# A change to a kernel

A Trainium2 kernel in Tile for eight cores. Each change is traced through the code before it is run; then its result is given, and at the end why.

## The inputs

From the reference program:

~~~python
kernel_name = 'mk_hybrid_d1_jaxref_r8_004daf'
~~~

The reference program's inputs, by name, type and shape, before any split over the cores:

~~~text
L0_attn_a_x: bfloat16 [4, 1024, 256]
L0_attn_a_w_qkv: bfloat16 [256, 768]
L0_attn_a_w_out: bfloat16 [256, 256]
L0_attn_a_ln_scale: bfloat16 [16]
L0_attn_a_ln_bias: bfloat16 [16]
L0_attn_b_delta: bfloat16 [256, 16, 1]
L0_attn_b_alpha: bfloat16 [256, 16, 1]
L0_attn_b_beta: bfloat16 [256, 16, 1]
L0_attn_b_gamma: bfloat16 [256, 16]
L0_ffn_gate_w: bfloat16 [16, 256]
L0_ffn_w1: bfloat16 [16, 352, 256]
L0_ffn_w2: bfloat16 [16, 256, 176]
L0_ffn_shared_w1: bfloat16 [704, 256]
L0_ffn_shared_w2: bfloat16 [256, 352]
~~~

## The kernel

This version passes the check below.

~~~python
import ml_dtypes
import numpy as np
import concourse.bass as bass
import concourse.tile as tile
from concourse import mybir
F32 = mybir.dt.float32
BF16 = mybir.dt.bfloat16
ACT = mybir.ActivationFunctionType
ALU = mybir.AluOpType
AX = mybir.AxisListType
GROUPS = [list(range(8))]
EPS = 1e-5
def input_shard_spec():
    return {}
def _tables():
    i = np.arange(128)
    ident = np.eye(128)
    same = (i[:, None] // 16) == (i[None, :] // 16)
    cen = ident - same / 16.0
    blk = same / 16.0
    hsel = ((i[:, None] // 16) == np.arange(8)[None, :]) / 16.0
    rep = (i[:, None] == (i[None, :] % 16)).astype(np.float64)
    even = ((i // 16) % 2 == 0).astype(np.float64)[:, None]
    tri = (i[None, :] >= i[:, None]).astype(np.float64)
    small = np.concatenate([ident, cen, blk, rep, even, 1 - even, hsel, tri], axis=1)
    inv = 1.0 / 10000.0 ** (np.arange(0, 16, 2, dtype=np.float32) / np.float32(16))
    ang = np.arange(1024, dtype=np.float32)[None, :] * inv[i % 8][:, None].astype(np.float32)
    sign = np.where((i % 16) < 8, -1.0, 1.0)[:, None]
    rope = np.concatenate([np.cos(ang), np.sin(ang) * sign], axis=1)
    return small.astype(ml_dtypes.bfloat16), rope.astype(ml_dtypes.bfloat16)
def kernel(tc: tile.TileContext, ins: dict, outs: list) -> None:
    nc = tc.nc
    x_in = ins["L0_attn_a_x"]
    wqkv = ins["L0_attn_a_w_qkv"]
    wout_in = ins["L0_attn_a_w_out"]
    out = outs[0]
    small_np, rope_np = _tables()
    small_d = nc.inline_tensor(small_np, name="tbl_small")
    rope_d = nc.inline_tensor(rope_np, name="tbl_rope")
    pid = nc.sync.partition_id()
    bat = pid % 4
    hf = pid // 4
    from contextlib import ExitStack
    with ExitStack() as st:
        cst = st.enter_context(tc.tile_pool(name="cst", bufs=1))
        wk = st.enter_context(tc.tile_pool(name="wk", bufs=2))
        pl = st.enter_context(tc.tile_pool(name="pl", bufs=4))
        ps = st.enter_context(tc.tile_pool(name="ps", bufs=1, space=bass.MemoryType.PSUM))
        dr = st.enter_context(tc.tile_pool(name="dr", bufs=1, space=bass.MemoryType.DRAM))
        def psum(tag, shape, dt=F32):
            return ps.tile(shape, dt, tag=tag, bufs={"s": 2, "f": 1, "o": 2}[tag], name="ps_" + tag)
        NOSYNC = mybir.DependencyInfo(mybir.DependencyClass.NoSync, mybir.DependencyReason.DATA)
        def behind(inst, earlier):
            tc.add_manual_dep(inst.ins, earlier.ins.name, NOSYNC, reason="issue order")
            return inst
        last = {}
        xb = cst.tile([128, 8, 256], BF16, name="xb")
        xv = x_in.rearrange("b (t p) d -> b p t d", p=128)
        for h in range(2):
            nc.sync.dma_start(
                out=xb[:, 4 * h : 4 * h + 4, :],
                in_=xv[bass.ds(bat, 1), :, 4 * h : 4 * h + 4, :].rearrange("o p t d -> (o p) t d"),
            )
            if h == 0:
                wsl = cst.tile([128, 2, 3, 128], BF16, name="wsl")
                wv = wqkv.rearrange("(k p) (s f c) -> f k p s c", p=128, s=3, f=2)
                for k in range(2):
                    nc.sync.dma_start(
                        out=wsl[:, k, :, :],
                        in_=wv[bass.ds(hf, 1), k, :, :, :].rearrange("o p s c -> (o p) s c"),
                    )
        small = cst.tile([128, 650], BF16, name="small")
        nc.scalar.dma_start(out=small[:], in_=small_d[:, :])
        rope = cst.tile([128, 2, 1024], BF16, name="rope")
        rv_ = rope_d[:, :].rearrange("p (s n) -> p s n", s=2)
        for c in range(2):
            nc.scalar.dma_start(out=rope[:, :, 512 * c : 512 * c + 512], in_=rv_[:, :, 512 * c : 512 * c + 512])
        ident, cen, blk, rep = (small[:, 128 * j : 128 * j + 128] for j in range(4))
        hsel = small[:, 514:522]
        tri = small[:, 522:650]
        lnp = cst.tile([128, 2], BF16, name="lnp")
        nc.vector.memset(lnp[:], 0.0)
        nc.gpsimd.dma_start(out=lnp[0:16, 0:1], in_=ins["L0_attn_a_ln_scale"][:].unsqueeze(1))
        nc.gpsimd.dma_start(out=lnp[0:16, 1:2], in_=ins["L0_attn_a_ln_bias"][:].unsqueeze(1))
        epst = cst.tile([128, 1], F32, name="epst")
        nc.vector.memset(epst[:], EPS)
        mhalf = cst.tile([128, 2], F32, name="mhalf")
        nc.vector.memset(mhalf[:], -0.5)
        nc.scalar.preload_act_table(ACT.Sqrt)
        w1 = ins["L0_ffn_w1"].rearrange("e o h -> (e o) h")
        w1T = cst.tile([128, 2, 5632], BF16, name="w1T")
        sw1T = cst.tile([128, 2, 704], BF16, name="sw1T")
        gwT = cst.tile([128, 2, 16], BF16, name="gwT")
        w2f = wk.tile([128, 16, 2, 176], BF16, name="w2f", tag="wide", bufs=2)
        w2n = wk.tile([128, 2, 22, 128], BF16, name="w2n", tag="wide", bufs=2)
        w2T = cst.tile([128, 22, 256], BF16, name="w2T")
        sw2f = cst.tile([128, 2, 384], BF16, name="sw2f")
        sw2T = cst.tile([128, 3, 256], BF16, name="sw2T")
        w1R = cst.tile([128, 2, 2, 6, 128], BF16, name="w1R")
        wout = cst.tile([128, 2, 256], BF16, name="wout")
        xres = cst.tile([128, 2, 2, 256], BF16, name="xres")
        dab = cst.tile([128, 2, 4, 16], BF16, name="dab")
        def load_weights():
            nc.gpsimd.memset(sw2f[:, :, 352:384], 0.0)
            nc.sync.dma_start_transpose(out=gwT[:], in_=ins["L0_ffn_gate_w"][:, :])
            nc.sync.dma_start_transpose(out=sw1T[:], in_=ins["L0_ffn_shared_w1"][:, :])
            nc.sync.dma_start(out=w2f[:], in_=ins["L0_ffn_w2"].rearrange("e (p k) i -> p e k i", k=2))
            nc.sync.dma_start(
                out=sw2f[:, :, 0:352], in_=ins["L0_ffn_shared_w2"].rearrange("(p k) i -> p k i", k=2)
            )
            for q in range(4):
                nc.sync.dma_start_transpose(
                    out=w1T[:, :, 1408 * q : 1408 * q + 1408], in_=w1[1408 * q : 1408 * q + 1408, :]
                )
            for k in range(2):
                nc.gpsimd.tensor_copy(out=w2n[:, k, 0:16, :], in_=w2f[:, :, k, 0:128])
                for kk in range(2):
                    nc.gpsimd.tensor_copy(
                        out=w2n[:, k, 16 + 3 * kk : 19 + 3 * kk, :].rearrange("p s (e j) -> p s e j", e=8),
                        in_=w2f[:, 8 * kk : 8 * kk + 8, k, 128:176].rearrange("p e (s j) -> p s e j", s=3),
                    )
            for k in range(2):
                nc.sync.dma_start_transpose(
                    out=sw2T[:, :, 128 * k : 128 * k + 128], in_=sw2f[:, k, :]
                )
                nc.sync.dma_start_transpose(
                    out=w2T[:, :, 128 * k : 128 * k + 128],
                    in_=w2n[:, k, :, :].rearrange("p t c -> p (t c)"),
                )
            for a in range(2):
                for tt in range(2):
                    for bb in range(2):
                        nc.sync.dma_start(
                            out=xres[64 * bb : 64 * bb + 64, a, tt, :],
                            in_=x_in[2 * tt + bb, bass.ds(pid * 64 + 512 * a, 64), :],
                        )
            nc.sync.dma_start(out=wout[:], in_=wout_in.rearrange("(k p) e -> p k e", p=128))
            for j, nm in enumerate(("delta", "alpha", "beta")):
                nc.sync.dma_start(
                    out=dab[:, :, j, :], in_=ins["L0_attn_b_" + nm].rearrange("(k p) n o -> p k (n o)", p=128)
                )
            nc.sync.dma_start(
                out=dab[:, :, 3, :], in_=ins["L0_attn_b_gamma"].rearrange("(k p) n -> p k n", p=128)
            )
        def load_weights2():
            w1Tv = w1T[:].rearrange("p k (e o) -> p k e o", e=16)
            for k in range(2):
                for g in range(2):
                    for kk in range(2):
                        o = 176 * g + 128
                        behind(nc.gpsimd.tensor_copy(
                            out=w1R[:, k, g, 3 * kk : 3 * kk + 3, :].rearrange("p s (e j) -> p s e j", e=8),
                            in_=w1Tv[:, k, 8 * kk : 8 * kk + 8, o : o + 48].rearrange("p e (s j) -> p s e j", s=3),
                        ), last["sq1"])
                        yield
        def transposes_done():
            for d, src in (
                (0, w1T[:, 0, 0:5632:1408]), (4, w2T[:, 21, 0:256:128]), (6, sw2T[:, 2, 0:256:128]),
                (8, sw1T[:, 0, 0:1]), (9, gwT[:, 0, 0:1]),
            ):
                n = src.shape[1]
                behind(nc.gpsimd.tensor_copy(out=recv[0][:, 0, d : d + n], in_=src), last["sq1"])
        dg = cst.tile([128, 4, 2, 128], BF16, name="dg")
        def conv_kernel():
            sg2 = cst.tile([128, 2, 2, 16], F32, name="sg2")
            behind(nc.scalar.activation(out=sg2[:], in_=dab[:, :, 0:2, :], func=ACT.Tanh, scale=0.5), last["sil"])
            nc.gpsimd.tensor_scalar(out=sg2[:], in0=sg2[:], scalar1=0.5, scalar2=0.5, op0=ALU.mult, op1=ALU.add)
            pp = cst.tile([128, 2, 16], F32, name="pp")
            qq = cst.tile([128, 2, 16], F32, name="qq")
            ww = cst.tile([128, 4, 2, 16], F32, name="ww")
            nc.gpsimd.tensor_mul(out=pp[:], in0=sg2[:, :, 0, :], in1=sg2[:, :, 1, :])
            nc.gpsimd.tensor_scalar(out=qq[:], in0=pp[:], scalar1=-1.0, scalar2=1.0, op0=ALU.mult, op1=ALU.add)
            nc.gpsimd.tensor_mul(out=pp[:], in0=pp[:], in1=dab[:, :, 2, :])
            nc.gpsimd.tensor_mul(out=pp[:], in0=pp[:], in1=dab[:, :, 3, :])
            nc.gpsimd.tensor_scalar(out=ww[:, 0], in0=pp[:], scalar1=0.25, scalar2=None, op0=ALU.mult)
            for s in range(1, 4):
                nc.gpsimd.tensor_mul(out=ww[:, s], in0=ww[:, s - 1], in1=qq[:])
            yield
            kc = cst.tile([128, 4, 2], F32, name="kc")
            behind(nc.vector.reduce_sum(out=kc[:], in_=ww[:], axis=AX.X), last["up"])
            for s in range(4):
                for k in range(2):
                    nc.gpsimd.tensor_mul(
                        out=dg[:, s, k, :], in0=ident, in1=kc[:, s, k : k + 1].to_broadcast([128, 128])
                    )
        warm = cst.tile([128, 512], BF16, name="warm")
        wsw = cst.tile([128, 2, 2, 128], BF16, name="wsw")
        gb = cst.tile([128, 2], F32, name="gb")
        ceng = cst.tile([128, 128], BF16, name="ceng")
        xn = xb
        hmask = cst.tile([128, 8], F32, name="hmask")
        nc.vector.tensor_scalar(out=hmask[:], in0=hsel, scalar1=16.0, scalar2=None, op0=ALU.mult)
        xnT = cst.tile([128, 2, 1024], BF16, name="xnT")
        kT = cst.tile([128, 1024], BF16, name="kT")
        qT = cst.tile([128, 8, 1024], BF16, name="qT")
        vv = cst.tile([128, 8, 8, 17], BF16, name="vv")
        def prep_small():
            for k in range(2):
                sv = wsl[:, k, 0:2, :].rearrange("p s (h t j) -> p (s h) t j", t=2, j=8)
                dv = wsw[:, k, :, :].rearrange("p s (h t j) -> p (s h) t j", t=2, j=8)
                for t in range(2):
                    nc.gpsimd.tensor_copy(out=dv[:, :, t, :], in_=sv[:, :, 1 - t, :])
            nc.vector.memset(warm[:], 0.0)
            wp = psum("f", [128, 512])
            for _ in range(18):
                nc.tensor.matmul(wp[:], lhsT=warm[:, 0:128], rhs=warm[:], start=True, stop=True)
            lnb = cst.tile([128, 128], BF16, name="lnb")
            nc.gpsimd.tensor_copy(out=lnb[:], in_=lnp[:, 0:1].to_broadcast([128, 128]))
            gbp = psum("o", [128, 130])
            nc.tensor.matmul(gbp[:, 0:128], lhsT=lnb[:], rhs=rep, start=True, stop=True)
            nc.tensor.matmul(gbp[:, 128:130], lhsT=rep, rhs=lnp[:], start=True, stop=True)
            nc.scalar.copy(out=gb[:], in_=gbp[:, 128:130])
            nc.vector.tensor_mul(out=ceng[:], in0=gbp[:, 0:128], in1=cen)
        wrk = [cst.tile([128, 4, 8], F32, name=f"wrk{c}") for c in range(2)]
        qf, sq, pcs, pgs, t12s = {}, {}, {}, {}, {}
        def ln_in(c):
            mv = cst.tile([128, 4, 2], F32, name=f"mvA{c}")
            sd = cst.tile([128, 4], F32, name=f"sdA{c}")
            nb = cst.tile([128, 4], F32, name=f"nbA{c}")
            for t in range(4):
                bs = pl.tile([128, 6], F32, name="bs")
                st_ = nc.vector.bn_stats(out=bs[:], in_=xb[:, 4 * c + t, :])
                if c == 1:
                    behind(st_, last["xnT0"])
                last["stat"] = nc.vector.bn_aggr(out=mv[:, t, :], in_=bs[:])
            nc.scalar.activation(out=sd[:], in_=mv[:, :, 1], func=ACT.Sqrt, bias=epst[:])
            yield
            nc.vector.reciprocal(out=sd[:], in_=sd[:])
            if c == 0:
                nc.vector.scalar_tensor_tensor(
                    out=nb[:], in0=mv[:, :, 0], scalar=-1.0, in1=sd[:], op0=ALU.mult, op1=ALU.mult
                )
            for t in range(4):
                xt_ = xb[:, 4 * c + t, :]
                if c == 0 and t == 3:
                    nc.scalar.activation(
                        out=xt_, in_=xt_, func=ACT.Identity, scale=sd[:, t : t + 1], bias=nb[:, t : t + 1]
                    )
                else:
                    nc.vector.tensor_scalar(
                        out=xt_, in0=xt_, scalar1=mv[:, t, 0:1], scalar2=sd[:, t : t + 1],
                        op0=ALU.subtract, op1=ALU.mult,
                    )
        def tr_in(c):
            pt = psum("s" if c else "o", [128, 2, 512], BF16)
            for k in range(2):
                for t in range(4):
                    nc.tensor.transpose(
                        pt[:, k, 128 * t : 128 * t + 128], xn[:, 4 * c + t, 128 * k : 128 * k + 128], ident
                    )
            nc.scalar.copy(out=xnT[:, 0, 512 * c : 512 * c + 512], in_=pt[:, 0])
            last[f"xnT{c}"] = nc.vector.tensor_copy(out=xnT[:, 1, 512 * c : 512 * c + 512], in_=pt[:, 1])
        def proj(c, s):
            cs = slice(512 * c, 512 * c + 512)
            pab = psum("s" if c == 0 else "f", [128, 2, 512])
            for w, W in enumerate((wsl, wsw)):
                for k in range(2):
                    nc.tensor.matmul(pab[:, w, :], lhsT=W[:, k, s, :], rhs=xnT[:, k, cs], start=k == 0, stop=k == 1)
            t12 = wk.tile([128, 2, 512], BF16, name="t12")
            mul = nc.vector.tensor_mul(out=t12[:], in0=pab[:], in1=rope[:, :, cs])
            if c == 0 and s == 0:
                behind(mul, last["stat"])
            t12s[c, s] = t12
        def center(c, s, part):
            t12 = t12s[c, s]
            if (c, s) not in pcs:
                if c == 0 and s == 0:
                    pcs[c, s], pgs[c, s] = psum("s", [128, 512])[:], psum("f", [128, 512])[:]
                elif c == 0:
                    pcs[c, s], pgs[c, s] = psum("o", [128, 512])[:], psum("o", [128, 512])[:]
                else:
                    pcg = psum("f", [128, 2, 512])
                    pcs[c, s], pgs[c, s] = pcg[:, 0, :], pcg[:, 1, :]
            o_, m_ = (pcs[c, s], cen) if part == 0 else (pgs[c, s], ceng[:])
            nc.tensor.matmul(o_, lhsT=m_, rhs=t12[:, 0], start=True, stop=False)
            nc.tensor.matmul(o_, lhsT=m_, rhs=t12[:, 1], start=False, stop=True)
            if part == 0:
                sq[c, s] = wk.tile([128, 512], BF16, name="sq")
                nc.scalar.activation(out=sq[c, s][:], in_=o_, func=ACT.Square)
        def scale_qk(c, s):
            cs = slice(512 * c, 512 * c + 512)
            pc, q_ = pcs[c, s], sq[c, s]
            nc.tensor.matmul(pc, lhsT=blk, rhs=q_[:], start=True, stop=True)
            sig = wk.tile([128, 512], F32, name="sig")
            last[f"sqrt{c}"] = nc.scalar.activation(out=sig[:], in_=pc, func=ACT.Sqrt, bias=epst[:])
            if s == 1:
                dst = kT[:, cs]
            else:
                qfull = wk.tile([128, 512], BF16, name="qf")
                dst = qfull[:]
            nc.vector.scalar_tensor_tensor(
                out=dst, in0=sig[:], scalar=gb[:, 1:2], in1=pgs[c, s], op0=ALU.mult, op1=ALU.add
            )
            if s == 0:
                qf[c] = qfull
        def key_scale(c):
            hs = psum("o", [128, 32])
            for t in range(4):
                nc.tensor.matmul(
                    hs[:, 8 * t : 8 * t + 8], lhsT=sq[c, 1][:, 128 * t : 128 * t + 128], rhs=hsel,
                    start=True, stop=True,
                )
            wf = wrk[c][:].rearrange("p t h -> p (t h)")
            add_ = nc.vector.tensor_scalar(out=wf, in0=hs[:], scalar1=EPS, scalar2=None, op0=ALU.add)
            if c == 0:
                behind(add_, last["mask"])
            nc.vector.tensor_mul(out=wf, in0=wf, in1=wf)
            nc.vector.reciprocal(out=wf, in_=wf)
        def heads(c, G):
            for h in range(G, 8, 2):
                last["mask"] = nc.vector.tensor_scalar(
                    out=qT[:, h, 512 * c : 512 * c + 512], in0=qf[c][:], scalar1=hmask[:, h : h + 1],
                    scalar2=None, op0=ALU.mult,
                )
        def values(c):
            pv = psum("o", [128, 4, 8, 16])
            for t in range(4):
                for k in range(2):
                    nc.tensor.matmul(
                        pv[:, t].rearrange("p h d -> p (h d)"),
                        lhsT=xnT[:, k, 512 * c + 128 * t : 512 * c + 128 * t + 128],
                        rhs=wsl[:, k, 2, :], start=k == 0, stop=k == 1,
                    )
            nc.vector.tensor_mul(
                out=vv[:, 4 * c : 4 * c + 4, :, 0:16], in0=pv[:],
                in1=wrk[c][:].unsqueeze(3).to_broadcast([128, 4, 8, 16]),
            )
            nc.gpsimd.tensor_copy(out=vv[:, 4 * c : 4 * c + 4, :, 16], in_=wrk[c][:])
        def keep_warm(tag, n):
            wp = psum(tag, [128, 512])
            for _ in range(n):
                nc.tensor.matmul(wp[:], lhsT=warm[:, 0:128], rhs=warm[:], start=True, stop=True)
        def phase_a0():
            run(ln_in(0))
            tr_in(0)
            keep_warm("f", 4)
            ln1 = ln_in(1)
            run(ln1, 1)
            proj(0, 1)
            proj(0, 0)
            run(ln1)
            keep_warm("f", 3)
            center(0, 1, 0)
            center(0, 1, 1)
            center(0, 0, 0)
            scale_qk(0, 1)
            center(0, 0, 1)
            scale_qk(0, 0)
            heads(0, 0)
            tr_in(1)
            key_scale(0)
            keep_warm("s", 3)
        def phase_a1():
            proj(1, 0)
            yield
            values(0)
            with tc.high_priority():
                proj(1, 1)
            yield
            heads(0, 1)
            with tc.high_priority():
                center(1, 0, 1)
                center(1, 0, 0)
            yield
            scale_qk(1, 0)
            yield
            center(1, 1, 1)
            center(1, 1, 0)
            heads(1, 0)
            yield
            scale_qk(1, 1)
            key_scale(1)
            heads(1, 1)
            yield
            values(1)
            yield
        recv = [cst.tile([128, 8, 64], BF16, name=f"recv{a}") for a in range(2)]
        aosrc = [cst.tile([128, 512], BF16, name=f"aosrc{a}") for a in range(2)]
        recvF = [cst.tile([128, 8, 256], BF16, name=f"recvF{t}") for t in range(2)]
        fsrc = [cst.tile([128, 2, 256], BF16, name=f"fsrc{a}") for a in range(2)]
        ORDER = [[0, 1, 3, 2], [0, 1, 2, 5, 3, 6, 4, 7]]
        def attention():
            ao, av = {}, {}
            pend, late = [], []
            def flush(p):
                P, a, G, m, qs, step = p
                if (a, G) not in av:
                    av[a, G] = psum("o", [128, 4, 4, 17])
                acc = av[a, G]
                for j in range(qs // 128, 4):
                    for r in range(4):
                        nc.tensor.matmul(
                            acc[:, j, r, :],
                            lhsT=P[:, r, 128 * j - qs : 128 * j - qs + 128],
                            rhs=vv[:, m, 2 * r + G, :],
                            start=(step == 0 and j == 0 and r == 0), stop=(step == 4 * a + 3), skip_group_check=True,
                        )
                if step == 4 * a + 3:
                    with tc.high_priority():
                        if G == 0:
                            ao[a] = wk.tile([128, 4, 8, 16], BF16, name="ao")
                        rd = wk.tile([128, 4, 4, 1], F32, name="rd")
                        nc.vector.reciprocal(out=rd[:], in_=acc[:, :, :, 16:17])
                        nc.vector.tensor_mul(
                            out=ao[a][:].rearrange("p j (r g) d -> p j r g d", g=2)[:, :, :, G, :],
                            in0=acc[:, :, :, 0:16], in1=rd[:].to_broadcast([128, 4, 4, 16]),
                        )
                    if G == 1:
                        late.append(a)
            def finish(a):
                with tc.high_priority():
                    pt = psum("o", [128, 512], BF16)
                    for j in range(4):
                        nc.tensor.transpose(
                            pt[:, 128 * j : 128 * j + 128], ao[a][:, j, :, :].rearrange("p h d -> p (h d)"), ident
                        )
                    nc.scalar.copy(out=aosrc[a][:], in_=pt[:])
                    alltoall(a)
            for a in range(2):
                for G in range(2):
                    for step, m in enumerate(ORDER[a]):
                        qs = max(0, 128 * m - 512 * a)
                        N = 512 - qs
                        P = wk.tile([128, 4, 512], BF16, name="P", bufs=4)
                        sqb = wk.tile([128, 4, 512], BF16, name="sqb", bufs=3)
                        W = 4 if N <= 256 else 2
                        for h in range(4 // W):
                            sc = psum("s", [128, W, 1024 // W])
                            for i in range(W):
                                nc.tensor.matmul(
                                    sc[:, i, 0:N],
                                    lhsT=kT[:, 128 * m : 128 * m + 128],
                                    rhs=qT[:, 2 * (W * h + i) + G, 512 * a + qs : 512 * a + 512],
                                    start=True, stop=True,
                                )
                            nc.scalar.activation(
                                out=sqb[:, W * h : W * h + W, 0:N], in_=sc[:, :, 0:N], func=ACT.Square
                            )
                        v = 3 if a == 1 or m == 0 else 2
                        nc.vector.tensor_mul(out=P[:, 0:v, 0:N], in0=sqb[:, 0:v, 0:N], in1=sqb[:, 0:v, 0:N])
                        last[f"sq{a}"] = nc.gpsimd.tensor_mul(
                            out=P[:, v:4, 0:N], in0=sqb[:, v:4, 0:N], in1=sqb[:, v:4, 0:N]
                        )
                        if m >= 4 * a:
                            nc.vector.tensor_mul(
                                out=P[:, 0:v, 0:128], in0=P[:, 0:v, 0:128],
                                in1=tri.unsqueeze(1).to_broadcast([128, v, 128]),
                            )
                            last[f"sq{a}"] = nc.gpsimd.affine_select(
                                out=P[:, v:4, 0:128], in_=P[:, v:4, 0:128], pattern=[[0, 4 - v], [1, 128]],
                                compare_op=ALU.is_ge, fill=0.0, base=0, channel_multiplier=-1,
                            )
                        if late:
                            finish(late.pop(0))
                        pend.append((P, a, G, m, qs, step))
                        while len(pend) > 3 or (a == 1 and G == 0 and step == 1 and pend[0][1] == 0):
                            flush(pend.pop(0))
                        yield
            while pend:
                flush(pend.pop(0))
                yield
            finish(late.pop(0))
        def alltoall(a, between=lambda: None):
            with tc.collective(replica_groups=GROUPS, shared_outs=[recv[a][:]], sems=1) as cc:
                (sem,) = cc.sems
                inc = cc.remote_dma_broadcast_einops(
                    recv[a][:], aosrc[a][:], remote_sem=sem, rearrange="R p (S i) -> S p R i"
                )
                between()
                cc.wait_inc(sem, inc, acquire=[recv[a][:]])
        xt = [[cst.tile([128, 2, 256], F32, name=f"x{n}_{a}") for n in range(3)] for a in range(2)]
        def layernorm2(src, dst):
            mv = wk.tile([128, 2, 2], F32, name="mv")
            rs = wk.tile([128, 2], F32, name="rs")
            for t in range(2):
                bs = pl.tile([128, 6], F32, name="bs")
                nc.vector.bn_stats(out=bs[:], in_=src[:, t, :])
                last["prio"] = nc.vector.bn_aggr(out=mv[:, t, :], in_=bs[:])
            nc.gpsimd.tensor_scalar(out=rs[:], in0=mv[:, :, 1], scalar1=EPS, scalar2=None, op0=ALU.add)
            nc.gpsimd.tensor_tensor(out=rs[:], in0=rs[:], in1=mhalf[:], op=ALU.pow)
            yield
            for t in range(2):
                ap = nc.vector.tensor_scalar(
                    out=dst[:, t, :], in0=src[:, t, :], scalar1=mv[:, t, 0:1], scalar2=rs[:, t : t + 1],
                    op0=ALU.subtract, op1=ALU.mult,
                )
                if "up" in last:
                    behind(ap, last["up"])
                last["prio"] = ap
        def transpose_tokens(xnn, dst, tag):
            pt = psum(tag, [128, 2, 2, 128], BF16)
            for tt in range(2):
                for k in range(2):
                    nc.tensor.transpose(pt[:, k, tt, :], xnn[:, tt, 128 * k : 128 * k + 128], ident)
            nc.scalar.copy(out=dst, in_=pt[:].rearrange("p k t c -> p k (t c)"))
        def outproj(a, tag):
            rv = recv[a][:].rearrange("p (h b) i -> p h (b i)", h=2)
            po = psum(tag, [128, 2, 256])
            for tt in range(2):
                for k in range(2):
                    nc.tensor.matmul(
                        po[:, tt, :], lhsT=rv[:, k, 128 * tt : 128 * tt + 128], rhs=wout[:, k, :],
                        start=k == 0, stop=k == 1,
                    )
            last["prio"] = nc.vector.tensor_add(out=xt[a][0][:], in0=po[:], in1=xres[:, a])
        def ffn_prep(a, n, x, tag, res):
            xnn = wk.tile([128, 2, 256], BF16, name="xnn")
            yield from layernorm2(x, xnn)
            xT = wk.tile([128, 2, 256], BF16, name="xT")
            yield
            transpose_tokens(xnn, xT[:], tag)
            res.append(xT)
            yield
            lg = psum(tag, [128, 2, 16])
            for tt in range(2):
                for k in range(2):
                    nc.tensor.matmul(
                        lg[:, tt, :], lhsT=xT[:, k, 128 * tt : 128 * tt + 128], rhs=gwT[:, k, :],
                        start=k == 0, stop=k == 1,
                    )
            cw = wk.tile([128, 2, 16], BF16, name="cw")
            l = wk.tile([128, 2, 16], F32, name="l")
            d = wk.tile([128, 2, 16], F32, name="d")
            m8 = wk.tile([128, 2, 8], F32, name="m8")
            th = wk.tile([128, 2, 16], F32, name="th")
            den = wk.tile([128, 2, 16], F32, name="den")
            ex = wk.tile([128, 2, 16], F32, name="ex")
            tot = wk.tile([128, 2, 1], F32, name="tot")
            mk = wk.tile([128, 2, 16], F32, name="mk")
            nc.scalar.copy(out=l[:], in_=lg[:])
            for tt in range(2):
                nc.vector.max(out=m8[:, tt, :], in_=l[:, tt, :])
            nc.gpsimd.tensor_sub(out=d[:], in0=l[:], in1=m8[:, :, 0:1].to_broadcast([128, 2, 16]))
            nc.scalar.activation(out=th[:], in_=d[:], func=ACT.Tanh, scale=0.5)
            nc.vector.tensor_tensor(
                out=mk[:], in0=l[:], in1=m8[:, :, 5:6].to_broadcast([128, 2, 16]), op=ALU.is_ge
            )
            nc.gpsimd.tensor_scalar(out=den[:], in0=th[:], scalar1=-1.0, scalar2=1.0, op0=ALU.mult, op1=ALU.add)
            nc.vector.reciprocal(out=den[:], in_=den[:])
            nc.vector.scalar_tensor_tensor(
                out=ex[:], in0=th[:], scalar=1.0, in1=den[:], op0=ALU.add, op1=ALU.mult
            )
            nc.vector.reduce_sum(out=tot[:], in_=ex[:], axis=AX.X)
            nc.gpsimd.tensor_mul(out=ex[:], in0=ex[:], in1=mk[:])
            nc.vector.reciprocal(out=tot[:], in_=tot[:])
            nc.gpsimd.tensor_mul(out=cw[:], in0=ex[:], in1=tot[:].to_broadcast([128, 2, 16]))
            yield
            pt = psum(tag, [16, 2, 128], BF16)
            for tt in range(2):
                nc.tensor.transpose(pt[:, tt, :], cw[:, tt, :], ident)
            ct = wk.tile([16, 256], BF16, name="ct")
            nc.scalar.copy(out=ct[:], in_=pt[:].rearrange("p t c -> p (t c)"))
            ctd = dr.tile([16, 256], BF16, name=f"ctd{a}{n}")
            nc.sync.dma_start(out=ctd[:], in_=ct[:])
            cbm = wk.tile([128, 16, 256], BF16, name="cbm", tag="wide", bufs=2)
            for q in range(2):
                nc.sync.dma_start(
                    out=cbm[:, 8 * q : 8 * q + 8, :],
                    in_=ctd[8 * q : 8 * q + 8, :].rearrange("e t -> (e t)").partition_broadcast(128).rearrange("p (e t) -> p e t", e=8),
                )
            cbr = wk.tile([128, 2, 256], BF16, name="cbr")
            for e8 in range(8):
                nc.sync.dma_start(
                    out=cbr[16 * e8 : 16 * e8 + 16, :, :],
                    in_=ctd[:].rearrange("(k e) t -> e k t", k=2)[e8, :, :].partition_broadcast(16),
                )
            res += [cbm, cbr]
            yield
        PAIRS = [[("s", 0), ("s", 1)]] + [[("m", 2 * e), ("m", 2 * e + 1)] for e in range(8)]
        PAIRS += [[("r", 2 * k), ("r", 2 * k + 1)] for k in range(3)] + [[("s", 2)]]
        def ffn(a, prep, x, dst, tags, hold, alt=False, tail=None):
            xT = prep[0]
            oacc = {}
            pend, second = [], []
            left = [26, 26]
            pairs = PAIRS[1:-1] + PAIRS[:1] + PAIRS[-1:] if hold < 9 else PAIRS
            def acc(tt):
                if tail:
                    if tt not in oacc:
                        oacc[tt] = psum("o", [128, 256])
                    return oacc[tt][:]
                if not oacc:
                    oacc[0] = psum("o", [128, 2, 256])
                return oacc[0][:, tt, :]
            def down(p, tts=(0, 1)):
                pair, ac, _ = p
                for i, (kind, k) in enumerate(pair):
                    R = 96 if (kind, k) == ("s", 2) else 128
                    w2 = sw2T[0:R, k, :] if kind == "s" else w2T[:, k if kind == "m" else 16 + k, :]
                    for tt in tts:
                        nc.tensor.matmul(
                            acc(tt), lhsT=ac[0:R, i, 128 * tt : 128 * tt + 128], rhs=w2,
                            start=(left[tt] == 26 and (tail is not None or tt == 0)), stop=(left[tt] == 1),
                            skip_group_check=True,
                        )
                        left[tt] -= 1
            def hp(v):
                return v.rearrange("p t (c k) -> p t k c", k=2)
            def add(t0, t1):
                src = oacc[t0][:].unsqueeze(1) if tail else oacc[0][:]
                nc.vector.tensor_add(
                    out=hp(dst[:, t0:t1]), in0=src.rearrange("p t (k c) -> p t k c", k=2), in1=hp(x[:, t0:t1])
                )
            todo, done_at, flip, cms = [], {}, iter(range(99)), {}
            def combine(pair, ac, _, idx=99):
                eng = nc.gpsimd if alt and next(flip) % 3 == 1 else nc.vector
                cbm, cbr = prep[1:]
                kind, k = pair[0]
                if kind == "m":
                    cb = cbm[:, k : k + 2, :]
                elif k == 2:
                    cb = cbr[:]
                else:
                    cb = cbr[:, k // 3 : k // 3 + 1, :].to_broadcast([128, 2, 256])
                cm = eng.tensor_mul(out=ac[:], in0=ac[:], in1=cb)
                if eng is nc.vector:
                    behind(cm, last["up"])
                    behind(cm, last["prio"])
                    cms[idx] = cm
            for idx, pair in enumerate(pairs):
                n = len(pair)
                R = 96 if n == 1 else 128
                tags.append(tags.pop(0))
                gu = psum(tags[-1], [128, 2, 2, 256])
                for i, (kind, k) in enumerate(pair):
                    for g in range(2):
                        for kk in range(2):
                            if kind == "s":
                                w = sw1T[:, kk, 352 * g + 128 * k : 352 * g + 128 * k + R]
                            elif kind == "m":
                                w = w1T[:, kk, 352 * k + 176 * g : 352 * k + 176 * g + 128]
                            else:
                                w = w1R[:, kk, g, k, :]
                            nc.tensor.matmul(
                                gu[0:R, i, g, :], lhsT=w, rhs=xT[:, kk, :], start=kk == 0, stop=kk == 1
                            )
                sg = wk.tile([128, 2, 256], BF16, name="sg", bufs=3)
                last["sil"] = nc.scalar.activation(out=sg[0:R, 0:n], in_=gu[0:R, 0:n, 0, :], func=ACT.Silu)
                ac = wk.tile([128, 2, 256], BF16, name="ac", bufs=11)
                last["up"] = nc.vector.tensor_mul(out=ac[0:R, 0:n], in0=gu[0:R, 0:n, 1, :], in1=sg[0:R, 0:n])
                if idx - 2 in cms:
                    behind(last["up"], cms[idx - 2])
                kind, k = pair[0]
                pend.append((pair, ac, idx))
                done_at[idx] = idx + 1
                if pair[0][0] != "s":
                    todo.append((pair, ac, idx))
                    done_at[idx] = 99
                for _ in range(2):
                    if todo and idx >= hold:
                        done_at[todo[0][2]] = idx + 1
                        combine(*todo.pop(0), idx)
                    if pend and idx > done_at[pend[0][2]]:
                        p = pend.pop(0)
                        if tail and p[2] >= 4:
                            down(p, (0,))
                            second.append(p)
                        else:
                            down(p)
                yield
            while todo:
                combine(*todo.pop(0))
            if not tail:
                while pend:
                    down(pend.pop(0))
                    yield
                add(0, 2)
                return
            while pend:
                second.append(pend.pop(0))
                down(second[-1], (0,))
            with tc.high_priority():
                add(0, 1)
                tail(0)
            for p in second:
                down(p, (1,))
            with tc.high_priority():
                add(1, 2)
                tail(1)
        def conv(a, x, dst, tag):
            xnn = wk.tile([128, 2, 256], BF16, name="xnn")
            yield from layernorm2(x, xnn)
            xp = wk.tile([128, 2, 448], BF16, name="xp")
            nc.gpsimd.memset(xp[:, :, 0:192], 0.0)
            yield
            transpose_tokens(xnn, xp[:, :, 192:448], tag)
            yield
            pc = psum(tag, [128, 2, 256])
            for tt in range(2):
                smax = 2 * tt + 1
                for k in range(2):
                    for s in range(smax + 1):
                        o = (2 * tt - s + 3) * 64
                        nc.tensor.matmul(
                            pc[:, tt, 128 * k : 128 * k + 128], lhsT=xp[:, k, o : o + 128], rhs=dg[:, s, k, :],
                            start=s == 0, stop=s == smax,
                        )
            sl = wk.tile([128, 2, 256], BF16, name="sl", bufs=1)
            nc.scalar.activation(out=sl[:], in_=pc[:], func=ACT.Silu)
            nc.vector.tensor_add(out=dst, in0=sl[:], in1=x)
        def gather(a, tt):
            with tc.collective(replica_groups=GROUPS, shared_outs=[recvF[tt][:]], sems=1) as cc:
                (sem,) = cc.sems
                inc = cc.remote_dma_broadcast_einops(
                    recvF[tt][:], fsrc[a][:, tt, :], remote_sem=sem, repeat="R p c -> S p R c"
                )
                cc.wait_inc(sem, inc, acquire=[recvF[tt][:]])
            for bb in range(2):
                nc.sync.dma_start(
                    out=out[2 * tt + bb, 512 * a : 512 * a + 512, :].rearrange("(r i) d -> i r d", i=64),
                    in_=recvF[tt][64 * bb : 64 * bb + 64, :, :],
                )
        def run(gen, n=None):
            k = 0
            while n is None or k < n:
                if next(gen, "end") == "end":
                    return False
                k += 1
            return True
        def prep_stage(a, n, tag, res):
            if n == 0:
                with tc.high_priority():
                    outproj(a, tag)
                gens = [ffn_prep(a, n, xt[a][0][:], tag, res)]
            else:
                gens = [conv(a, xt[a][1][:], xt[a][2][:], tag), ffn_prep(a, n, xt[a][2][:], tag, res)]
            for g in gens:
                more = True
                while more:
                    with tc.high_priority():
                        more = next(g, "end") != "end"
                    if more:
                        yield
        def weave(main, side, gaps):
            for g in gaps:
                run(main, g)
                run(side, 1)
        PEQ = {mybir.EngineType.PE}
        load_weights()
        with tc.manual_schedule(engines=PEQ):
            prep_small()
            phase_a0()
            at = attention()
            a1 = phase_a1()
            weave(at, a1, (0, 1, 1, 1, 2, 1, 1))
            behind(nc.scalar.preload_act_table(ACT.Silu), last["sqrt1"])
            run(at, 3)
            transposes_done()
            w1r = load_weights2()
            weave(at, w1r, (2, 1))
            r10, r11, r20, r21 = [], [], [], []
            p10 = prep_stage(0, 0, "f", r10)
            run(at, 1)
            run(p10, 1)
            weave(at, w1r, (1,))
            run(p10, 1)
            weave(at, w1r, (1, 1))
            run(p10, 1)
            weave(at, w1r, (1,))
            run(p10, 1)
            tg = ["f"]
            f10 = ffn(0, r10, xt[0][0][:], xt[0][1][:], tg, 5)
            run(f10, 1)
            weave(at, w1r, (1, 1))
            run(f10, 1)
            run(at, 1)
            run(p10)
            run(at, 1)
            run(f10, 1)
            run(at, 2)
            tg[:] = ["s", "f", "s"]
            run(f10, 1)
            while run(at, 1):
                run(f10, 1)
            run(w1r)
            ck = conv_kernel()
            run(ck, 1)
            p11 = prep_stage(1, 0, "o", r11)
            weave(f10, p11, (2, 1, 3))
            run(ck)
            run(f10)
            f11 = ffn(1, r11, xt[1][0][:], xt[1][1][:], ["s", "f", "s"], 9, True)
            weave(f11, p11, (1,))
            p20 = prep_stage(0, 1, "o", r20)
            weave(f11, p20, (0, 1, 2))
            weave(f11, p11, (2,))
            weave(f11, p20, (1, 1, 3, 1))
            run(f11)
            f20 = ffn(0, r20, xt[0][2][:], fsrc[0][:], ["s", "f", "s"], 6, True)
            weave(f20, p20, (1,))
            p21 = prep_stage(1, 1, "o", r21)
            weave(f20, p21, (0, 1, 3, 1, 1, 3, 1))
            run(f20)
            f21 = ffn(
                1, r21, xt[1][2][:], fsrc[1][:], ["s", "f", "s"], 6, True, tail=lambda tt: gather(1, tt)
            )
            weave(f21, p21, (1,))
            with tc.high_priority():
                gather(0, 0)
                gather(0, 1)
            run(f21)
~~~

## The check

Each version is built for the chip and then run in the instruction-level simulator with its race detector on. The run must end, and the outputs must be finite and agree with the reference within bounds. A version can fail by a data race, a semaphore race, a deadlock, NaN or inf, wrong values, a read of memory that it has not written, or a refusal by the build. The simulator fills memory that was never written with NaN and refuses most reads of bytes that still belong to an earlier tile. Tile gives a tile its slot at its first write; tiles of one tag take their slots in the order in which the code first writes them, while other ready work may be reordered; a deadlock over slots is found when the kernel is built. The race detector takes semaphore waits and drains, with what follows from them, as order. Queue order serves between TensorE's matmuls and transposes, except in the row-tile case below; on another engine it does not order a compute instruction's write after an earlier compute instruction's read, whatever the distance. It also counts as data races, when nothing orders them, two engines on one PSUM bank and 32-partition quadrant, reads included; two matmuls from different row tiles of one tiling mode into one bank and quadrant; and two Pool instructions in which different Q7 cores both read or both write the same 16 partitions, the cores being counted from each operand's start partition. A wait on an engine's compute instruction covers its earlier compute instructions. Most reads of SBUF or PSUM bytes last written under another tensor's name are refused, padding included.

## Change 1, to the kernel above

~~~diff
--- before.py
+++ after.py
@@ -634,6 +634,8 @@
                             nc.tensor.matmul(
                                 gu[0:R, i, g, :], lhsT=w, rhs=xT[:, kk, :], start=kk == 0, stop=kk == 1
                             )
+                    if i == 0 and tags[0] == tags[-1]:
+                        yield
                 sg = wk.tile([128, 2, 256], BF16, name="sg", bufs=3)
                 last["sil"] = nc.scalar.activation(out=sg[0:R, 0:n], in_=gu[0:R, 0:n, 0, :], func=ACT.Silu)
                 ac = wk.tile([128, 2, 256], BF16, name="ac", bufs=11)
@@ -760,14 +762,12 @@
             run(p10, 1)
             tg = ["f"]
             f10 = ffn(0, r10, xt[0][0][:], xt[0][1][:], tg, 5)
-            run(f10, 1)
-            weave(at, w1r, (1, 1))
-            run(f10, 1)
-            run(at, 1)
-            run(p10)
-            run(at, 1)
-            run(f10, 1)
-            run(at, 2)
+            for step in range(6):
+                run(at, 1)
+                run(w1r, 1)
+                run(f10, 1)
+                if step == 2:
+                    run(p10)
             tg[:] = ["s", "f", "s"]
             run(f10, 1)
             while run(at, 1):
~~~

### Trace

1. The diff, in order.
 - Hunk 1, in `ffn`: inside `for i, (kind, k) in enumerate(pair)`, after the `g`/`kk` matmuls, `if i == 0 and tags[0] == tags[-1]: yield`. It touches the PSUM tile `gu` of tag `tags[-1]`, which is now left half written across a suspension.
 - Hunk 2, in the driver: the interleaving of `at`, `w1r`, `f10` and `p10` becomes six trips of `run(at, 1)`, `run(w1r, 1)`, `run(f10, 1)`, with `run(p10)` after the `f10` call of trip 2. It touches PSUM tags "f", "s" and "o", and the issue order on TensorE.

2. When does the new yield fire? `tags.append(tags.pop(0))` rotates the list first. For `tg = ["f"]` the list stays `["f"]`, so `tags[0] == tags[-1]` holds for every pair. For `["s", "f", "s"]` the rotations are `["f","s","s"]` (last "s", first "f": no), `["s","s","f"]` (no), `["s","f","s"]` (yes). So every third pair of the later ffn calls also pauses, with a "s" tile open.

3. Counts of generator calls in hunk 2. Before: `at` is advanced 2 + 1 + 1 + 2 = 6 times, `f10` 3 times and `w1r` 2 times. After: `at` 6, `w1r` up to 6, `f10` 6. `load_weights2` has 2·2·2 = 8 yields; earlier weaves use 2 + 1 + 2 + 1 = 6, so two copies remain and the later calls return at once, since `run` accepts a finished generator. Six half steps of `f10` make three whole pairs, so `tg[:] = ["s", "f", "s"]` still lands on a pair boundary. These counts agree with the old ones.

4. State of `f10` trip by trip. `hold` is 5, so `pairs = PAIRS[1:-1] + ...` and pair 0 is `("m", 0), ("m", 1)`.
 - Trip 0: `gu = psum("f", ...)`, four matmuls into `gu[:, 0]`, mid yield.
 - Trip 1: four matmuls into `gu[:, 1]`, then Silu (`last["sil"]`) and the multiply `last["up"]`, end-of-pair yield.
 - Trip 2: a new `gu` of tag "f" for pair 1, four matmuls into `gu[:, 0]`, mid yield. The matmuls for `gu[:, 1]`, the Silu and the multiply of that tile are not yet traced.
 - Then `run(p10)` at `step == 2`.

5. What is left in `p10` at that moment? `p10` is `prep_stage(0, 0, "f", r10)`. It has been advanced four times. Call 1 runs `outproj` and stops at the yield in `layernorm2`. Call 2 applies the normalisation and stops after the `xT` tile. Call 3 runs `transpose_tokens` and `res.append(xT)`. Call 4 computes `lg`, `cw` and stops. Call 5, the one inside `run(p10)`, therefore starts at `pt = psum(tag, [16, 2, 128], BF16)` with tag "f", followed by two `nc.tensor.transpose` into it. The transposes are TensorE instructions, and so is the rest of `gu`.

6. How many slots has tag "f"? `bufs={"s": 2, "f": 1, "o": 2}[tag]` gives one. Could `pt` take its slot while pair 1's `gu` holds it? A slot is given at the first write; `gu` has had its first write in trip 2, so it owns the only "f" slot. That slot is freed by a release that depends on all accessors of `gu`; still to come are the four remaining matmuls into `gu[:, 1]`, the Silu read of `gu[0:R, 0:n, 0, :]` and the multiply's read of `gu[0:R, 0:n, 1, :]`. All of these are traced in trip 3, after `run(p10)`.

7. Could TensorE run the trip 3 matmuls ahead of the transpose, so that the release comes anyway? The whole region is under `with tc.manual_schedule(engines=PEQ)` with `PEQ = {mybir.EngineType.PE}`, so the TensorE order is the traced order: `gu[:, 0]` matmuls, then the `pt` transposes, then trip 3's attention matmuls and the `gu[:, 1]` matmuls. The `tc.high_priority()` around `next(g, "end")` raises `pt` further rather than lowering it. The Trainium skill on TensorE states that only LDWEIGHTS is pulled ahead, while MATMULs stay in program order, so the hardware offers no escape either.

8. The cycle: the transpose into `pt` waits for the "f" slot; the slot waits for pair 1's Silu and multiply; those wait for the matmuls into `gu[:, 1]`; those stand behind the transpose on TensorE. Does any line break it? In the version before, `run(p10)` followed the second `run(f10, 1)`, each of which ended a whole pair, so both readers of `gu` were already traced. Here trip 2 is an even trip, which always ends in the middle of a pair. Nothing between the mid yield and `pt` touches the rest of `gu`. The cycle stands on every schedule.

9. Remaining places, briefly. In trips 0 and 1 the `at` step between the halves uses tags "s" and "o" only, so "f" is not asked for there. In later ffn calls a "s" `gu` stays open at a mid yield while attention takes "s" tiles; "s" has two slots, and each `sc` is read by its own Square, traced in the same step, so the second slot cycles. The side generators `p11`, `p20`, `p21` use tag "o", so they do not ask for the open slot. The accumulation flags per `(i, g)` region are unchanged: each group's two `kk` matmuls finish before the yield, so no group is split by it.

10. Weighing: the half-written "f" tile crossed by `p10`'s "f" tile is certain and independent of timing. A deadlock over slots is found when the kernel is built, before any data is produced, so a value fault or a race cannot come first. The forecast is a deadlock at the `pt` transposes of `ffn_prep(0, 0)`.

Verdict before the run: it deadlocks (chance of passing: 3 in 100).

### Result

The version deadlocked.

~~~text
concourse.bass_interp.DeadlockException: Deadlock detected!
Tile ps_f_1035 (needed by I-1036, InstMatmult from kernel.py::550) is waiting for a slot of tag 'f' of pool 'ps' (bufs=1); all of that tag's slots are held by ps_f_1030.
If the tiles on a line above must be live at the same time, raise bufs= for their tag or give some of them another tag.
Core 0, ins I-1037, InstMatmult from kernel.py::550 deadlocked waiting for instruction I-1036, InstMatmult from kernel.py::550 to start in instruction I-1037
Core 0, ins I-1039, InstTensorCopy from kernel.py::552 deadlocked waiting for instruction I-1037, InstMatmult from kernel.py::550 to complete in instruction I-1039
Core 0, ins I-1039, InstTensorCopy from kernel.py::552 deadlocked waiting for instruction I-1036, InstMatmult from kernel.py::550 to complete in instruction I-1039
Core 0, ins I-1041, InstDMACopy from kernel.py::554 deadlocked waiting for instruction I-1039, InstTensorCopy from kernel.py::552 to complete in instruction I-1041
Core 0, ins I-1043, InstDMACopy from kernel.py::557 deadlocked waiting for instruction I-1041, InstDMACopy from kernel.py::554 to complete in instruction I-1043
Core 0, ins I-1044, InstDMACopy from kernel.py::557 deadlocked waiting for instruction I-1041, InstDMACopy from kernel.py::554 to complete in instruction I-1044
Core 0, ins I-1046, InstDMACopy from kernel.py::563 deadlocked waiting for instruction I-1041, InstDMACopy from kernel.py::554 to complete in instruction I-1046
Core 0, ins I-1047, InstDMACopy from kernel.py::563 deadlocked waiting for instruction I-1041, InstDMACopy from kernel.py::554 to complete in instruction I-1047
Core 0, ins I-1049, InstDMACopy from kernel.py::563 deadlocked waiting for instruction I-1041, 
~~~

## Trying a fix

Steps 6 to 8 hold: `ps_f_1035` is the `pt` of `ffn_prep`, needed by I-1036, and `ps_f_1030` is pair 1's half-written `gu`, holding tag 'f' (bufs=1). `run(p10)` must follow trip 3, which traces both readers of `gu`. The message's end is cut.

~~~diff
--- before.py
+++ after.py
@@ -767,5 +767,5 @@
                 run(w1r, 1)
                 run(f10, 1)
-                if step == 2:
+                if step == 3:
                     run(p10)
             tg[:] = ["s", "f", "s"]
~~~

After trip 3 pair 1 has its Silu and its multiply, so the "f" slot can come free before `pt`, as in the passing kernel. Trips 4 and 5 form pair 2. The new risk is a second crossing: pair 5 of `f10` pauses on "s", but `at` has by then made 24 steps and only flushes into "o". The later side generators also use "o", and `down` keeps its order by index. A hidden slot fault looks unlikely. Chance of passing: 90 in 100.

The patched version passed the check.

The pass confirms that `pt` gets the "f" slot once pair 1 is closed, and that the pauses left on tag "s" bring no slot fault; the patched version was not run on a chip. The patch cures the fault and keeps both hunks; `run(p10)` only comes one trip later. "`run(p10)` must follow trip 3" is too strong: trip 1 also ends a pair, though `step == 1` was not run.

## Why change 1 failed

The rule comes from the code and the message: tag "f" has `bufs=1`, and an open tile may not span another first write of its tag by TensorE when `manual_schedule(engines=PEQ)` fixes the TensorE order and the open tile's remaining matmuls are traced later. The original kernel was safe because each `f10` call ended a whole pair, so both readers of `gu` were traced before any other generator resumed.

On a chip. The build stops while the instructions are being ordered, so no program exists and nothing reaches a chip.

The trace in hindsight. The forecast was right, and steps 6 to 8 decided it. Recounting agrees: four earlier `run(p10, 1)` calls, so `pt` is in the fifth; six `w1r` calls made and two left; six `at` calls there in both versions; three whole pairs of `f10` after six half steps.

One clause of step 9 is false, without weight for the verdict: attention takes no "s" tile while an "s" `gu` is open. Its 8 + 16 = 24 score steps are used up by the 18 earlier `at` calls and the six trips, before `tg[:] = ["s", "f", "s"]`; the `at` calls left only flush and finish, on tag "o", and `at` has ended before `f11` starts.

Step 9's conclusion that the later mid yields on tag "s" are harmless is borne out: the patched version keeps the test `tags[0] == tags[-1]` and passes the check.

To carry over. When a yield is placed between two halves of a PSUM tile under a fixed TensorE order, count the calls to find which of them end in the middle of a tile. Then check whether any other generator resumed there has TensorE first write a tile of the same tag while every slot of that tag is held by a tile that cannot be released without TensorE work traced later.
